# A change to a kernel

A Trainium2 kernel in raw Bass. Each change is traced through the code before it is run; then its result is given, and at the end why.

## The inputs

From the reference program:

~~~python
kernel_name = 'mk_lm_tower_d2_tok_ids768_r4_53eee7'
~~~

The reference program's inputs, by name, type and shape:

~~~text
x: int32 [16, 128]
mask_BS_i1_0: int32 [16, 128]
L0_tok_tok_table: float32 [30522, 192]
L0_tok_seg_table: float32 [2, 192]
L0_tok_pos_table: float32 [128, 192]
L0_tok_gamma: float32 [192]
L0_tok_beta: float32 [192]
L0_attn_w_norm1: float32 [192]
L0_attn_W_in: float32 [384, 192]
L0_attn_W_gate: float32 [384, 192]
L0_attn_W_xproj: float32 [128, 384]
L0_attn_W_dt: float32 [384, 96]
L0_attn_b_dt: float32 [384]
L0_attn_A_log: float32 [384, 16]
L0_attn_D_skip: float32 [384]
L0_attn_W_out: float32 [192, 384]
L0_attn_w_ffn_norm: float32 [192]
L0_attn_W_up: float32 [512, 192]
L0_attn_W_gate_ffn: float32 [512, 192]
L0_attn_W_down: float32 [192, 512]
L0_ffn_W1: float32 [8, 768, 192]
L0_ffn_b1: float32 [8, 768]
L0_ffn_W2: float32 [8, 192, 768]
L0_ffn_b2: float32 [8, 192]
L0_ffn_Wr1: float32 [192, 192]
L0_ffn_br1: float32 [192]
L0_ffn_Wr2: float32 [8, 192]
L0_ffn_br2: float32 [8]
L1_attn_c_attn_w: float32 [192, 576]
L1_attn_c_attn_b: float32 [576]
L1_attn_c_proj_w: float32 [192, 192]
L1_attn_c_proj_b: float32 [192]
L1_ffn_gate_w: float32 [16, 192]
L1_ffn_w1: float32 [16, 512, 192]
L1_ffn_w2: float32 [16, 192, 512]
L1_ffn_w3: float32 [16, 512, 192]
L1_ffn_sw1: float32 [1024, 192]
L1_ffn_sw2: float32 [192, 1024]
L1_ffn_sw3: float32 [1024, 192]
~~~

## The kernel

This version passes the check below. Parts that the changes do not touch are left out, as marked.

~~~python
from contextlib import ExitStack
import concourse.bass as bass
from concourse import mybir
F32 = mybir.dt.float32
I32 = mybir.dt.int32
BF16 = mybir.dt.bfloat16
ACT = mybir.ActivationFunctionType
ALU = mybir.AluOpType
AXX = mybir.AxisListType.X
ds = bass.ds
P = 128
B = 16
D = 192
KH = 96
CT = 4
NCH = B // CT
CN = CT * P
NST = 16
DG = 3
FF0 = 4
E0, E1 = 8, 16
EF0, EF1 = 6, 4
SF = 8
H = 12
HD = D // H
NEG = -3.0e38
LN_EPS, RMS_EPS = 1e-5, 1e-6
def blocks_needed(experts):
# ... lines 29 to 41 stand in the diff
          w_up, w_gf, w_down, w_r1, w_r2, w_qk, w_v, w_proj, w_g, w_s1, w_s3, w_s2, e0_in, e0_out, e1_in, e1_out,
          out):
    with ExitStack() as ctx:
        def sb(name, shape, dt=F32):
            return ctx.enter_context(nc.sbuf_tensor(name, shape, dt))
# ... lines 47 to 53 stand in the diff
        tok_i = sb("tok_i", [P, B], I32)
        seg_i = sb("seg_i", [P, B], I32)
        cst = sb("cst", [P, C_END])
        row = sb("row", [P, R_END])
        col = sb("col", [P, V_END])
# ... lines 59 to 78 left out
        ew_in_all = [sb(f"ew_in{k}", [P, 2048]) for k in range(2)]
# ... lines 80 to 92 left out
        arena = sb("arena", [P, 13 * 1536 + FF0 * CN])
        def part(n, words, parts=P):
            return arena[0:parts, n:n + words]
# ... lines 96 to 115 left out
        rden = part(13312, H)
        smax = part(13328, H)
        actT1 = part(17920, SF * CN).rearrange("p (f t) -> p f t", f=SF)
        xb = [part(6144 + 256 * k, D) for k in range(2)]
# ... lines 120 to 137 stand in the diff
        s_hn, s_hnT, s_xT = sem("s_hn"), sem("s_hnT"), sem("s_xT")
        s_z, s_gate, s_sig, s_zs = sem("s_z"), sem("s_gate"), sem("s_sig"), sem("s_zs")
        s_xd, s_xbc, s_dti, s_bcp, s_dt, s_spf, s_sp = [sem(n) for n in ("s_xd", "s_xbc", "s_dti", "s_bcp", "s_dt", "s_spf", "s_sp")]
        s_step, s_bch = sem("s_step"), sem("s_bch")
        s_cb, s_bfree, s_cfree = sem("s_cb"), sem("s_bfree"), sem("s_cfree")
        s_decfree, s_cbfree = sem("s_decfree"), sem("s_cbfree")
        s_dec, s_scan, s_cs, s_hc, s_sumd = sem("s_dec"), sem("s_scan"), sem("s_cs"), sem("s_hc"), sem("s_sumd")
        s_y, s_yT, s_op, s_opr = sem("s_y"), sem("s_yT"), sem("s_op"), sem("s_opr")
# ... lines 146 to 152 stand in the diff
        s_xb = [[sem(f"s_xb_{m}{k}") for k in range(2)] for m in range(2)]
        s_w1f = [[sem(f"s_w1f_{m}{k}") for k in range(2)] for m in range(2)]
        s_w2f = [[sem(f"s_w2f_{m}{k}") for k in range(2)] for m in range(2)]
        s_xbf = [[sem(f"s_xbf_{m}{k}") for k in range(2)] for m in range(2)]
        s_bt, s_bx, s_bh, s_ba, s_by, s_yb, s_bg = [[sem(f"{n}{m}") for m in range(2)] for n in ("s_bt", "s_bx", "s_bh", "s_ba", "s_by", "s_yb", "s_bg")]
        s_ybf = [[sem(f"s_ybf_{m}{k}") for k in range(2)] for m in range(2)]
        s_yo = [[sem(f"s_yo_{m}{k}") for k in range(2)] for m in range(2)]
        s_g = [sem(f"s_g{m}") for m in range(2)]
        t_xn, t_xnT, t_xT, t_qk, t_qkT, t_v, t_vr = [sem(n) for n in ("t_xn", "t_xnT", "t_xT", "t_qk", "t_qkT", "t_v", "t_vr")]
        t_s, t_ms, t_sm, t_p, t_pt, t_pT, t_o, t_or = [sem(n) for n in ("t_s", "t_ms", "t_sm", "t_p", "t_pt", "t_pT", "t_o", "t_or")]
        t_oT, t_oTs, t_pr, t_fn, t_fnT, t_fT = [sem(n) for n in ("t_oT", "t_oTs", "t_pr", "t_fn", "t_fnT", "t_fT")]
        t_rs, t_rsr, t_g, t_u, t_sl, t_act, t_dn, t_ch = [sem(n) for n in ("t_rs", "t_rsr", "t_g", "t_u", "t_sl", "t_act", "t_dn", "t_ch")]
        s_fin, s_out = sem("s_fin"), sem("s_out")
        ctx.enter_context(nc.allow_non_contiguous_dma("small vectors"))
        block = ctx.enter_context(nc.Block())
        mixed_banks = [(2, 3), (4, 5), (6, 7), (0, 0), (0, 0), (0, 0), (0, 0), (0, 1)]
        last_banks = [(0, 1), (2, 3), (4, 5)] * 2 + [(0, 1), (2, 3)]
        qk_order = (4, 5, 0, 1, 2, 3)
        @block.sync
        def _(sp):
            sp.dma_start(tok_i[:, :], tok).then_inc(s_idx, 16)
            sp.dma_start(seg_i[:, :], seg).then_inc(s_idx, 16)
# ... lines 175 to 179 left out
                     (ws1, w_s1), (ws3, w_s3), (ws2, w_s2)]
            for dst, src in small:
# ... lines 182 to 201 stand in the diff
                        sp.nop(nofuse=True)
                        sp.dma_start(ew_in[k][:, 0:n_in], t_in[ds(e[k], 1), :, :].rearrange("a p n -> (a p) n"))\
                          .then_inc(s_w1[m][k], 16)
                    for k in range(2):
                        sp.wait_ge(s_w2f[m][k], i + 1)
                        sp.nop(nofuse=True)
                        sp.dma_start(ew_out[k][:, 0:n_out], t_out[ds(e[k], 1), :, :].rearrange("a p n -> (a p) n"))\
                          .then_inc(s_w2[m][k], 16)
# ... lines 210 to 217 stand in the diff
                  .then_inc(s_out, 16)
            sp.wait_ge(s_out, NCH * 16)
        @block.gpsimd
        def _(pool):
            pool.wait_ge(s_idx, 32)
# ... lines 223 to 238 left out
            def embed_affine(c, n):
                pool.wait_ge(s_fn, c + n)
                h = h_rows[:, c * CT:(c + n) * CT, :]
                pool.tensor_tensor(h, h, spread_row(row[:, R_GAM:R_GAM + D], n), ALU.mult)
# ... lines 243 to 249 stand in the diff
                    pool.wait_ge(s_cs, n + 1)
                    pool.wait_ge(s_sumd, n + 1)
                    pool.tensor_tensor(hc[k], hid[k], bcs[:, k, 1:2, :].broadcast_to((P, DG, CN)), ALU.mult)\
                        .then_inc(s_hc, 1)
                    pool.drain().then_inc(s_cfree, 1)
                    if first and s == 6:
# ... lines 256 to 261 stand in the diff
            embed(1)
            embed_affine(0, 1)
            embed(2)
            embed_sum(1, 1)
# ... lines 266 to 281 stand in the diff
                        pool.wait_ge(s_yb[m], i * 2 + k + 1)
                        pool.nop(nofuse=True)
                        pool.dma_start(expert_rows[m][ds((i * 2 + k) * P, P), :], yb[k]).then_inc(s_yo[m][k], 16)
# ... lines 285 to 287 left out
            def gather(m, nb):
                for k in range(2):
                    pool.wait_ge(s_yo[m][k], 16 * (nb // 2))
                for c in range(NCH):
                    for t in range(c * CT, (c + 1) * CT):
                        for r, g in ((0, g1), (1, g2)):
# ... lines 294 to 301 stand in the diff
        def _(act):
            act.wait_ge(s_sm, 4 * 16)
            act.activation(neg_a, col[:, V_ALOG:V_END].rearrange("p (g s) -> p g s", g=DG), ACT.Exp).then_inc(s_neg, 1)
# ... lines 305 to 337 left out
            def scan_chunk(i, first, last):
                def keep_rows(s):
                    n = i * NST + s
                    act.wait_ge(s_cb, n + 1)
                    act.wait_ge(s_bfree, n + 1)
                    act.wait_ge(s_cfree, n + 1)
                    act.activation(bcs[:, s % 2, :, :], ps[:, 0:2, :], ACT.Copy).then_inc(s_cs, 1)
                    act.drain().then_inc(s_cbfree, 1)
                if first:
                    keep_rows(0)
                for s in range(NST):
                    k, n = s % 2, i * NST + s
                    act.wait_ge(s_decfree, n + 1)
                    for g in range(DG):
                        o = dec[k][:, g, :].rearrange("p (b t) -> p b t", b=CT)
                        t = dtT[:, g, :].rearrange("p (b t) -> p b t", b=CT)
                        act.activation(o[:, :, 1:P], t[:, :, 1:P], ACT.Exp, scale=neg_a[:, g, s:s + 1])
                    act.drain().then_inc(s_dec, 1)
                    if s + 1 < NST or not last:
                        keep_rows(s + 1)
                    if not first:
                        if s == 0:
                            take_y(i - 1)
                    if not last:
                        if s in (5, 6, 7):
                            enter_gates(i + 1, (s - 5,))
                        if s == 8:
                            enter_low(i + 1)
                        if s == 9:
                            enter_parts(i + 1)
                        if s == 12:
                            enter_exp()
                            enter_ln()
                        if s == 15:
                            take_steps(i + 1)
                    if not first:
                        if s in (10, 11):
                            leave_silu(i - 1, ((0,), (1, 2, 3))[s - 10])
                        if s == 14:
                            leave_router(i - 1)
# ... lines 378 to 388 left out
            with act.Fori(1, NCH - 1) as i:
                scan_chunk(i, False, False)
            scan_chunk(NCH - 1, False, True)
            take_y(NCH - 1)
            leave_silu(NCH - 1, range(FF0))
# ... lines 394 to 402 stand in the diff
                for k in range(2):
                    act.wait_ge(s_w2[0][k], i * 16 + 16)
                    act.wait_ge(s_bh[0], i * 2 + k + 1)
                    for f in range(EF0):
# ... lines 407 to 409 left out
            def shared_silu(i, f, banks):
                act.wait_ge(t_g, i * SF + f + 1)
                act.activation(actT1[:, f, :], ps[:, banks[f][0], :], ACT.Silu).then_inc(t_sl, 1)
            def attention_chunk(i, first):
                if not first:
                    shared_silu(i - 1, 0, mixed_banks)
                    shared_silu(i - 1, 1, mixed_banks)
                for n, f in enumerate(qk_order):
                    act.wait_ge(t_qk, i * 6 + n + 1)
                    act.activation(qkT[:, f, :], ps[:, 2 + f, :], ACT.Identity, bias=col[:, V_BQK + f:V_BQK + f + 1])\
                        .then_inc(t_qkT, 1)
                if not first:
                    shared_silu(i - 1, 2, mixed_banks)
                for t in range(CT):
                    act.wait_ge(t_sm, i * CT + t + 1)
                    act.activation(sm[t % 2], sm[t % 2], ACT.Exp, scale=HD ** -0.5)
                    act.drain().then_inc(t_p, 1)
                    if not first:
                        shared_silu(i - 1, 3 + t, mixed_banks)
                    if t >= 2:
                        act.wait_ge(t_o, i * CT + t - 1)
                    for a, bank in ((0, 6), (1, 7), (2, 6)):
                        act.wait_ge(t_pt, (i * CT + t) * 3 + a + 1)
                        act.activation(pT[t % 2][:, 4 * a:4 * a + 4, :], ps[:, bank, :].rearrange("p (h q) -> p h q", h=4), ACT.Copy)\
                            .then_inc(t_pT, 1)
                if not first:
                    shared_silu(i - 1, 7, mixed_banks)
# ... lines 437 to 450 left out
        def _(pe):
# ... lines 452 to 459 left out
                return last
# ... lines 461 to 466 stand in the diff
            def enter_in(c, g, after=None):
                m = slice(g * P, (g + 1) * P)
                if g == 0:
                    pe.wait_ge(s_xT, c + 1)
                    if after is not None:
                        pe.wait_ge(s_fT, after)
# ... lines 473 to 530 left out
            def scan_chunk(i, first, last):
# ... lines 532 to 535 left out
                for s in range(NST):
# ... lines 537 to 551 left out
                    if not last:
# ... lines 553 to 557 left out
                            enter_low(i + 1)
# ... lines 559 to 565 stand in the diff
                        if s == 10:
# ... lines 567 to 577 left out
                    for g in range(DG):
                        add = pe.matmul(ps[:, 2 + g, :], ident, hc[s % 2][:, g, :], start=False, stop=(s == NST - 1))
                    add.then_inc(s_sumd, 1)
# ... lines 581 to 583 left out
            pe.wait_ge(s_wa, 12 * 16)
# ... lines 585 to 592 left out
            scan_chunk(0, True, False)
# ... lines 594 to 611 stand in the diff
                    pe.sem_inc(s_w1f[m][k], 1)
                    pe.sem_inc(s_w2f[m][k], 1)
                n_in = fg * P
                def turn(i):
                    for k in range(2):
                        pe.wait_ge(s_xb[m][k], i * 16 + 16)
# ... lines 618 to 620 left out
                def pair(i, more):
                    for k in range(2):
                        pe.wait_ge(s_bx[m], i * 2 + k + 1)
                        pe.wait_ge(s_w1[m][k], i * 16 + 16)
                        for half in range(2 if gated else 1):
                            for f in range(fg):
                                bank = 1 + 2 * k + (half if gated else f // 4)
# ... lines 628 to 640 left out
                turn(0)
# ... lines 642 to 648 stand in the diff
                accumulate(ps[:, banks[f][0], :], [(ws1[:, k, m], xTS[:, k, :]) for k in range(2)]).then_inc(t_g, 1)
            def shared_up(i, f, banks):
                m = slice(f * P, (f + 1) * P)
                if banks[f][0] == banks[f][1]:
                    pe.wait_ge(t_sl, i * SF + f + 1)
                accumulate(ps[:, banks[f][1], :], [(ws3[:, k, m], xTS[:, k, :]) for k in range(2)]).then_inc(t_u, 1)
            def shared_down(i, bank):
                pe.wait_ge(t_act, i * SF + SF)
# ... lines 657 to 663 stand in the diff
                        shared_gate(i - 1, f, mixed_banks)
# ... lines 665 to 668 left out
                for n, f in enumerate(qk_order):
                    if not first and n == 0:
                        pe.wait_ge(t_rsr, i)
                    if not first and n in (2, 4):
                        pe.wait_ge(t_act, (i - 1) * SF + n // 2)
# ... lines 674 to 683 left out
                def scores(t):
# ... lines 685 to 709 left out
                for t in range(CT + 1):
                    if t + 1 < CT:
                        scores(t + 1)
                    if t < CT:
                        if not first:
                            pe.wait_ge(t_act, (i - 1) * SF + 3 + t)
# ... lines 716 to 727 left out
                if not first:
                    pe.wait_ge(t_act, (i - 1) * SF + 7)
                    shared_gate(i - 1, 7, mixed_banks)
                    shared_up(i - 1, 7, mixed_banks)
                pe.wait_ge(t_oTs, i + 1)
# ... lines 733 to 738 stand in the diff
                transposes(nr, 6).then_inc(t_fnT, 1)
                pe.wait_ge(t_fT, i + 1)
                for j in range(CT):
                    last = accumulate(ps[:, 6, j * E1:(j + 1) * E1], [(xTS[:, k, j * P:(j + 1) * P], wg[:, k, :]) for k in range(2)])
                last.then_inc(t_rs, 1)
# ... lines 744 to 758 stand in the diff
                shared_up(c, f, last_banks)
            pe.wait_ge(s_pos[1], 1)
            shared_down(c, 6)
            pe.wait_ge(t_ch, NCH)
            expert_blocks(1, NB1, EF1, True)
        @block.vector
        def _(ve):
# ... lines 766 to 793 left out
            def norm(dst, src, eps, rms=False, n=CT):
                moments(src, n)
                rstd(yy[:, 0:n], n, eps, rms)
                for j in range(n):
                    if rms:
                        ve.tensor_scalar(dst[:, j, :], src[:, j, :], yy[:, j:j + 1], None, ALU.mult)
                    else:
                        ve.tensor_scalar(dst[:, j, :], src[:, j, :], mv[:, j, 0:1], yy[:, j:j + 1], ALU.subtract, ALU.mult)
            def rows_of(bank):
# ... lines 803 to 809 stand in the diff
            ve.tensor_copy(sel[:, :], cst[0:KH, C_SEL:C_SEL + 32])
            for g in range(DG):
                ve.tensor_scalar(diag_d[:, g, :], ident, col[:, V_DSK + g:V_DSK + g + 1], None, ALU.mult)
# ... lines 813 to 827 left out
            def enter_scale(c):
# ... lines 829 to 831 left out
                ve.drain().then_inc(s_hn, 1)
# ... lines 833 to 837 left out
            def enter_z(c, gs):
                for g in gs:
                    ve.wait_ge(s_z, c * DG + g + 1)
                    ve.wait_ge(s_sig, c * DG + g + 1)
                    ve.tensor_tensor(zT[:, g, :], ps[:, (6, 5, 7)[g], :], tA[:, g, :], ALU.mult).then_inc(s_zs, 1)
# ... lines 843 to 876 left out
            def leave_act(c, fs):
                for f in fs:
                    ve.wait_ge(s_sl, c * FF0 + f + 1)
                    ve.tensor_tensor(actT0[:, f, :], actT0[:, f, :], ps[:, (6, 5, 7, 6)[f], :], ALU.mult).then_inc(s_act, 1)
# ... lines 881 to 894 left out
            def leave_scores(c):
                ve.wait_ge(s_sc, c + 1)
# ... lines 897 to 902 stand in the diff
                for s in range(NST):
                    k, n = s % 2, i * NST + s
                    ve.wait_ge(s_cs, n + 1)
                    ve.tensor_tensor(bxs, uT, bcs[:, k, 0:1, :].broadcast_to((P, DG, CN)), ALU.mult)
# ... lines 907 to 909 left out
                    ve.tensor_tensor_scan(hid[k].rearrange("p g t -> p (g t)"), dec[k].rearrange("p g t -> p (g t)"),
                                          bxs.rearrange("p g t -> p (g t)"), 0.0, ALU.mult, ALU.add).then_inc(s_scan, 1)
# ... lines 912 to 939 left out
                    if first:
                        if s == 7:
# ... lines 942 to 947 stand in the diff
            ve.wait_ge(s_neg, 1)
            ve.tensor_scalar(neg_a, neg_a, -1.0, None, ALU.mult)
# ... lines 950 to 957 left out
            scan_chunk(0, True, False)
# ... lines 959 to 1053 stand in the diff
                def turn(i):
                    for k in range(2):
# ... lines 1056 to 1059 left out
                def pair(i, more):
# ... lines 1061 to 1068 left out
                    for k in range(2):
# ... lines 1070 to 1073 left out
                        else:
                            last = ve.tensor_tensor(yb[k], ps[:, 5 + k, 0:D], ew_out[k][:, EF0 * D + EF0:], ALU.add)
                        last.then_inc(s_yb[m], 1)
                        ve.drain().then_inc(s_w2f[m][k], 1)
                turn(0)
# ... lines 1079 to 1085 stand in the diff
                    ve.scalar_tensor_tensor(out=dst(j), in0=g1[:, ds(t0 + j, 1), :], scalar=gate_w[:, 0, ds(t0 + j, 1)],
                                            in1=src(j), op0=ALU.mult, op1=ALU.add)
                ve.drain()
                for j in range(CT):
                    ve.scalar_tensor_tensor(out=dst(j), in0=g2[:, ds(t0 + j, 1), :], scalar=gate_w[:, 1, ds(t0 + j, 1)],
# ... lines 1091 to 1100 left out
            def shared_mul(i, f, banks):
                ve.wait_ge(t_u, i * SF + f + 1)
                ve.wait_ge(t_sl, i * SF + f + 1)
                ve.tensor_tensor(actT1[:, f, :], actT1[:, f, :], ps[:, banks[f][1], :], ALU.mult).then_inc(t_act, 1)
# ... lines 1105 to 1109 left out
            def attention_chunk(i, first, more):
                chunk = h_rows[:, ds(i * CT, CT), :]
                if not first:
                    shared_mul(i - 1, 0, mixed_banks)
                    shared_mul(i - 1, 1, mixed_banks)
                ve.wait_ge(t_xnT, i + 1)
                ve.tensor_copy(xT[:, :, :], ps[0:KH, 0:2, :])
                ve.drain().then_inc(t_xT, 1)
# ... lines 1118 to 1123 stand in the diff
                                     ps[:, b, 0:2 * D].rearrange("p (t h d) -> p t h d", t=2, h=H),
                                     row[:, R_BV:R_BV + D].rearrange("p (a h d) -> p a h d", a=1, h=H).broadcast_to((P, 2, H, HD)),
                                     ALU.add)
# ... lines 1127 to 1162 left out
                ve.tensor_tensor(rows, rows, rows_of(4), ALU.add)
                ve.drain()
                norm(nr, chunk, LN_EPS)
                ve.drain().then_inc(t_fn, 1)
# ... lines 1167 to 1187 stand in the diff
            expert_rows_out(1, NB1, True)
            with ve.Fori(0, NCH) as i:
                ve.wait_ge(s_g[1], i * (2 * CT * 16) + 2 * CT * 16)
                hr = lambda j: h_rows[:, ds(i * CT + j, 1), :]
                add_experts(1, hr, hr, i * CT)
                ve.drain().then_inc(s_fin, 1)
def kernel(**inputs):
# ... lines 1195 to 1211 left out
    c[:, C_ONE:C_ONE + P] = 1
    c[:, C_CAUSAL:C_CAUSAL + P] = np.where(i[:, None] >= i, 0, NEG)
    for r in range(3):
        c[32 * r:32 * r + 32, C_SEL:C_SEL + 32] = np.eye(32)
# ... lines 1216 to 1222 stand in the diff
        o = np.zeros((w.shape[0], H, 32), w.dtype)
        o[:, :, :HD] = w.reshape(w.shape[0], H, HD)
# ... lines 1225 to 1231 left out
    e0_in = np.stack([halves(w.T).reshape(KH, -1) for w in a["L0_ffn_W1"]])
    e0_out = np.stack([np.concatenate([groups(w2.T).reshape(P, -1), columns(b1, P), np.broadcast_to(b2, (P, D))], 1)
                       for w2, b1, b2 in zip(a["L0_ffn_W2"], a["L0_ffn_b1"], a["L0_ffn_b2"])])
    e1_in = np.stack([np.concatenate([halves(w1.T).reshape(KH, -1), halves(w3.T).reshape(KH, -1)], 1)
                      for w1, w3 in zip(a["L1_ffn_w1"], a["L1_ffn_w3"])])
    e1_out = np.stack([groups(w2.T).reshape(P, -1) for w2 in a["L1_ffn_w2"]])
    named = dict(
# ... lines 1239 to 1247 left out
        e0_in=e0_in, e0_out=e0_out, e1_in=e1_in, e1_out=e1_out)
# ... lines 1249 to 1255 left out
~~~

## The check

Each version is built for the chip and then run in the instruction-level simulator with its race detector on. The run must end, and the outputs must be finite and agree with the reference within bounds. A version can fail by a data race, a semaphore race, a deadlock, NaN or inf, wrong values, a read of memory that it has not written, or a refusal by the build. The simulator fills memory that was never written with NaN and refuses most reads of bytes that still belong to an earlier tile. The race detector takes semaphore waits and drains, with what follows from them, as order. Queue order serves between TensorE's matmuls and transposes, except in the row-tile case below; on another engine it does not order a compute instruction's write after an earlier compute instruction's read, whatever the distance. It also counts as data races, when nothing orders them, two engines on one PSUM bank and 32-partition quadrant, reads included; two matmuls from different row tiles of one tiling mode into one bank and quadrant; and two Pool instructions in which different Q7 cores both read or both write the same 16 partitions, the cores being counted from each operand's start partition. A wait on an engine's compute instruction covers its earlier compute instructions. Most reads of SBUF or PSUM bytes last written under another tensor's name are refused, padding included.

## Change 1, to the kernel above

~~~diff
--- before.py
+++ after.py
@@ -29,13 +29,14 @@
     n = 2 * B * P // P + experts - 1
     return n + n % 2
 NB0, NB1 = blocks_needed(E0), blocks_needed(E1)
+REG = (B + 1) * P
 C_ID, C_TRI, C_ONE, C_CAUSAL = 0, 128, 256, 384
 C_SEL = 512
 C_REV = C_SEL + 32
 C_THR = C_REV + 16
 C_BLK = C_THR + 16
-C_RES = C_BLK + NB1
-C_END = C_RES + 256
+C_REG = C_BLK + NB1
+C_END = C_REG + E1
 R_GAM, R_BET, R_BV, R_BP, R_BR2, R_END = 0, D, 2 * D, 3 * D, 4 * D, 4 * D + E0
 V_N1, V_NF, V_BR1, V_BDT, V_DSK, V_BQK, V_ALOG, V_END = 0, 2, 4, 6, 9, 12, 18, 18 + DG * NST
 def tower(nc, tok, seg, tok_tab, seg_tab, pos_tab, consts, rows, cols, w_in, w_gate, w_xdt, w_xbc, w_dt, w_out,
@@ -47,7 +48,7 @@
         def sem(name):
             return ctx.enter_context(nc.semaphore(name))
         ps = ctx.enter_context(nc.psum_tensor("ps", [P, 8, 512], F32))
-        sorted_rows = [nc.dram_tensor(f"sorted{n}", (nb * P, D), F32, kind="Internal").ap() for n, nb in ((0, NB0), (1, NB1))]
+        sorted_rows = [nc.dram_tensor(f"sorted{n}", (ne * REG + P, D), F32, kind="Internal").ap() for n, ne in ((0, E0), (1, E1))]
         expert_rows = [nc.dram_tensor(f"expert{n}", (nb * P, D), F32, kind="Internal").ap() for n, nb in ((0, NB0), (1, NB1))]
         h_rows = sb("h_rows", [P, B, D])
         x_rows = sb("x_rows", [P, B, D])
@@ -120,18 +121,26 @@
         xbT = [part(6656 + 256 * k, 2 * P, KH).rearrange("p (k t) -> p k t", k=2) for k in range(2)]
         hbT = [part(7168 + 768 * k, EF0 * P).rearrange("p (f t) -> p f t", f=EF0) for k in range(2)]
         yb = [part(8704 + 256 * k, D) for k in range(2)]
-        NR = 256
-        def rt(n, words=NR):
-            return part(9216 + NR * n, words)
         sc1 = sb("sc1", [P, B, E1])
         sc0 = sc1[:, :, 0:E0]
+        hot_all = [sb(f"hot{r}", [P, B * E1]) for r in range(2)]
+        row_f = sb("row_f", [P, 2, B])
+        row_i = sb("row_i", [P, 2, B], I32)
+        seen_all = sb("seen", [P, E1])
+        best = sb("best", [P, 2, B])
         gate_w = sb("gate_w", [P, 2, B])
         pos_i = sb("pos_i", [P, 2, B], I32)
         eid = sb("eid", [1, NB1], I32)
-        zero = ew_in_all[1][:, 0:768]
+        rid = sb("rid", [1, NB1], I32)
+        zid = sb("zid", [1, E1], I32)
+        zero = sb("zero", [P, D])
+        def rt(n, words=256):
+            return ew_in_all[1][:, 256 * n:256 * n + words]
+        def tiles_by(words, t0, nt, ne):
+            return words[:, t0 * ne:(t0 + nt) * ne].rearrange("p (t e) -> p t e", e=ne)
         ident = cst[:, C_ID:C_ID + P]
         bproj_b = row[:, R_BP:R_BP + D].rearrange("p (a d) -> p a d", a=1).broadcast_to((P, CT, D))
-        s_idx, s_sm, s_wa, s_wb, s_zero, s_zz = sem("s_idx"), sem("s_sm"), sem("s_wa"), sem("s_wb"), sem("s_zero"), sem("s_zz")
+        s_idx, s_sm, s_wa, s_wb = sem("s_idx"), sem("s_sm"), sem("s_wa"), sem("s_wb")
         s_emb = [sem(f"s_emb{c}") for c in range(NCH)]
         s_cst, s_neg = sem("s_cst"), sem("s_neg")
         s_fsum, s_fn, s_femb = sem("s_fsum"), sem("s_fn"), sem("s_femb")
@@ -146,7 +155,8 @@
         s_hf, s_hfT, s_fT = sem("s_hf"), sem("s_hfT"), sem("s_fT")
         s_gu, s_sl, s_act, s_dn = sem("s_gu"), sem("s_sl"), sem("s_act"), sem("s_dn")
         s_xn, s_xnT, s_rT, s_r1, s_hr, s_sc, s_ch = [sem(n) for n in ("s_xn", "s_xnT", "s_rT", "s_r1", "s_hr", "s_sc", "s_ch")]
-        s_mask, s_rank, s_dl, s_ex, s_pos = [[sem(f"{n}{m}") for m in range(2)] for n in ("s_mask", "s_rank", "s_dl", "s_ex", "s_pos")]
+        s_mask, s_rank, s_row, s_tot, s_dl, s_ex, s_pos, s_zero = [[sem(f"{n}{m}") for m in range(2)] for n in
+                                                                    ("s_mask", "s_rank", "s_row", "s_tot", "s_dl", "s_ex", "s_pos", "s_zero")]
         s_scat = [sem(f"s_scat{m}") for m in range(2)]
         s_w1 = [[sem(f"s_w1_{m}{k}") for k in range(2)] for m in range(2)]
         s_w2 = [[sem(f"s_w2_{m}{k}") for k in range(2)] for m in range(2)]
@@ -182,20 +192,20 @@
                 sp.dma_start(dst, src).then_inc(s_sm, 16)
             for dst, src in first:
                 sp.dma_start(dst, src).then_inc(s_wa, 16)
-            sp.wait_ge(s_zz, 1)
-            sp.wait_ge(s_hn, 1)
-            for m, nb in ((0, NB0), (1, NB1)):
-                dst = sorted_rows[m].rearrange("(p n c) d -> p n (c d)", p=P, c=4)
-                sp.dma_start(dst, zero.rearrange("p (a c) -> p a c", a=1).broadcast_to((P, nb // 4, 768)))\
-                  .then_inc(s_zero, 16)
-            def expert_loads(m, nb, t_in, t_out, n_in, n_out):
+            def expert_loads(m, ne, nb, t_in, t_out, n_in, n_out):
                 sp.wait_ge(s_pos[m], 1)
-                sp.wait_ge(s_scat[m], 32 * 16)
+                sp.dma_start(sorted_rows[m][ne * REG:ne * REG + P, :], zero[:, :]).then_inc(s_zero[m], 16)
+                with sp.Fori(0, ne) as e:
+                    r = sp.value_load(zid[0:1, ds(e, 1)], min_val=0, max_val=ne * REG - P)
+                    sp.dma_start(sorted_rows[m][ds(r, P), :], zero[:, :]).then_inc(s_zero[m], 16)
+                sp.wait_ge(s_scat[m], 2 * B * 16)
+                sp.wait_ge(s_zero[m], (ne + 1) * 16)
                 with sp.Fori(0, nb // 2) as i:
                     for k in range(2):
                         sp.wait_ge(s_xbf[m][k], i + 1)
                         sp.nop(nofuse=True)
-                        sp.dma_start(xb[k], sorted_rows[m][ds((i * 2 + k) * P, P), :]).then_inc(s_xb[m][k], 16)
+                        r = sp.value_load(rid[0:1, ds(i * 2 + k, 1)], min_val=0, max_val=ne * REG)
+                        sp.dma_start(xb[k], sorted_rows[m][ds(r, P), :]).then_inc(s_xb[m][k], 16)
                     e = [sp.value_load(eid[0:1, ds(i * 2 + k, 1)], min_val=0, max_val=t_in.shape[0] - 1) for k in range(2)]
                     for k in range(2):
                         sp.wait_ge(s_w1f[m][k], i + 1)
@@ -210,8 +220,8 @@
             sp.wait_ge(s_ch, NCH)
             for dst, src in later:
                 sp.dma_start(dst, src).then_inc(s_wb, 16)
-            expert_loads(0, NB0, e0_in, e0_out, 2 * EF0 * P, EF0 * D + EF0 + D)
-            expert_loads(1, NB1, e1_in, e1_out, 4 * EF1 * P, EF1 * D)
+            expert_loads(0, E0, NB0, e0_in, e0_out, 2 * EF0 * P, EF0 * D + EF0 + D)
+            expert_loads(1, E1, NB1, e1_in, e1_out, 4 * EF1 * P, EF1 * D)
             for c in range(NCH):
                 sp.wait_ge(s_fin, c + 1)
                 sp.dma_start(out[c * CT:(c + 1) * CT].rearrange("t p d -> p t d"), h_rows[:, c * CT:(c + 1) * CT, :])\
@@ -243,7 +253,13 @@
                 pool.drain()
                 pool.tensor_tensor(h, h, spread_row(row[:, R_BET:R_BET + D], n), ALU.add)
                 pool.drain().then_inc(s_femb, n)
-            def scan_chunk(i, first):
+            def scatter(m, n, t0, nt):
+                pool.wait_ge(s_row[m], n)
+                for t in range(t0, t0 + nt):
+                    for r in range(2):
+                        pool.indirect_dma_start(sorted_rows[m], bass.IndirectOffsetOnAxis(row_i[:, r, t:t + 1], 0),
+                                                x_rows[:, t, :], None).then_inc(s_scat[m], 16)
+            def scan_chunk(i, first, last):
                 for s in range(NST):
                     k, n = s % 2, i * NST + s
                     pool.wait_ge(s_scan, n + 1)
@@ -256,6 +272,8 @@
                         embed_sum(2, 2)
                     if first and s == 8:
                         embed_affine(2, 2)
+                    if last and s in (8, 9, 10, 11):
+                        scatter(0, 1, 2 * (s - 8), 2)
             embed(0)
             pool.wait_ge(s_sm, 4 * 16)
             embed_sum(0, 1)
@@ -266,16 +284,10 @@
             embed(3)
             embed_affine(1, 1)
             pool.sem_inc(s_cfree, 2)
-            scan_chunk(0, True)
-            with pool.Fori(1, NCH) as i:
-                scan_chunk(i, False)
-            def scatter(m):
-                pool.wait_ge(s_zero, 32)
-                pool.wait_ge(s_pos[m], 1)
-                for t in range(B):
-                    for r in range(2):
-                        pool.indirect_dma_start(sorted_rows[m], bass.IndirectOffsetOnAxis(pos_i[:, r, t:t + 1], 0),
-                                                x_rows[:, t, :], None).then_inc(s_scat[m], 16)
+            scan_chunk(0, True, False)
+            with pool.Fori(1, NCH - 1) as i:
+                scan_chunk(i, False, False)
+            scan_chunk(NCH - 1, False, True)
             def store_blocks(m, nb):
                 with pool.Fori(0, nb // 2) as i:
                     for k in range(2):
@@ -294,8 +306,9 @@
                             pool.indirect_dma_start(g[:, t, :], None, expert_rows[m],
                                                     bass.IndirectOffsetOnAxis(pos_i[:, r, t:t + 1], 0)).then_inc(s_g[m], 16)
                     pool.wait_ge(s_g[m], (c + 1) * 2 * CT * 16)
-            for m, nb in ((0, NB0), (1, NB1)):
-                scatter(m)
+            for m, nb, parts in ((0, NB0, ((2, 8, 4), (3, 12, 4))), (1, NB1, ((1, 0, 12), (2, 12, 4)))):
+                for n, t0, nt in parts:
+                    scatter(m, n, t0, nt)
                 store_blocks(m, nb)
                 gather(m, nb)
         @block.scalar
@@ -394,9 +407,9 @@
             leave_router(NCH - 1)
             def route_exp(m, ne):
                 act.wait_ge(s_dl[m], 1)
-                act.activation(rt(5, B), rt(4, B), ACT.Exp)
+                act.activation(rt(3, B), rt(2, B), ACT.Exp)
                 if m:
-                    act.activation(rt(7, B * ne), rt(6, B * ne), ACT.Exp)
+                    act.activation(rt(5, B * ne), rt(4, B * ne), ACT.Exp)
                 act.drain().then_inc(s_ex[m], 1)
             route_exp(0, E0)
             with act.Fori(0, NB0 // 2) as i:
@@ -461,6 +474,14 @@
             def row_slot(bank, j):
                 return ps[:, bank + j // 2, (j % 2) * D:(j % 2 + 1) * D]
             pe.wait_ge(s_sm, 4 * 16)
+            def route_ranks(m, ne, n, nt, bank):
+                pe.wait_ge(s_mask[m], n)
+                pe.matmul(ps[:, bank, 0:nt * ne], cst[:, C_ONE:C_ONE + P], rt(2, nt * ne), start=True, stop=False)
+                pe.matmul(ps[:, bank, 0:nt * ne], cst[:, C_TRI:C_TRI + P], rt(1, nt * ne), start=False, stop=True)\
+                    .then_inc(s_rank[m], 1)
+            def route_totals(m, ne, bank):
+                pe.matmul(ps[:, bank, 0:ne], cst[:, C_ONE:C_ONE + P], seen_all[:, 0:ne], start=True, stop=True)\
+                    .then_inc(s_tot[m], 1)
             def enter_turn(c):
                 pe.wait_ge(s_hn, c + 1)
                 transposes(nrF, 5).then_inc(s_hnT, 1)
@@ -559,7 +580,11 @@
                         if s == 8:
                             enter_steps(i + 1)
                     if not first:
+                        if s == 5 and last:
+                            route_ranks(0, E0, 1, 2 * CT, 7)
                         if s == 9:
+                            if last:
+                                pe.wait_ge(s_row[0], 1)
                             if not last:
                                 pe.wait_ge(s_spf, i + 2)
                             leave_mlp(i - 1, 0)
@@ -594,18 +619,17 @@
             with pe.Fori(1, NCH - 1) as i:
                 scan_chunk(i, False, False)
             scan_chunk(NCH - 1, False, True)
+            pe.wait_ge(s_ch, NCH - 1)
+            route_ranks(0, E0, 2, CT, 7)
             leave_out(NCH - 1)
             leave_turn(NCH - 1)
+            pe.wait_ge(s_row[0], 2)
             for f in range(FF0):
                 leave_mlp(NCH - 1, f)
             leave_down(NCH - 1)
             leave_turn_again(NCH - 1)
             leave_router(NCH - 1)
             leave_scores(NCH - 1)
-            def route_counts(m, ne):
-                pe.wait_ge(s_mask[m], 1)
-                pe.matmul(ps[:, 6, 0:B * ne], cst[:, C_TRI:C_TRI + P], rt(2, B * ne), start=True, stop=True)
-                pe.matmul(ps[:, 7, 0:B * ne], cst[:, C_ONE:C_ONE + P], rt(2, B * ne), start=True, stop=True).then_inc(s_rank[m], 1)
             def expert_blocks(m, nb, fg, gated):
                 for k in range(2):
                     pe.sem_inc(s_xbf[m][k], 1)
@@ -642,7 +666,8 @@
                 with pe.Fori(0, nb // 2 - 1) as i:
                     pair(i, True)
                 pair(nb // 2 - 1, False)
-            route_counts(0, E0)
+            route_ranks(0, E0, 3, CT, 6)
+            route_totals(0, E0, 5)
             expert_blocks(0, NB0, EF0, False)
             def shared_gate(i, f, banks):
                 m = slice(f * P, (f + 1) * P)
@@ -657,7 +682,7 @@
                 for j in range(CT):
                     last = accumulate(row_slot(bank, j), [(actT1[:, f, j * P:(j + 1) * P], ws2[:, f, :]) for f in range(SF)])
                 last.then_inc(t_dn, 1)
-            def attention_chunk(i, first):
+            def attention_chunk(i, first, last):
                 if not first:
                     pe.wait_ge(t_fT, i)
                     for f in range(2):
@@ -733,6 +758,9 @@
                 for j in range(CT):
                     last = accumulate(row_slot(4, j), [(xT[:, k, j * P:(j + 1) * P], wproj[:, k, :]) for k in range(2)])
                 last.then_inc(t_pr, 1)
+                if last:
+                    pe.wait_ge(t_act, (i - 1) * SF + SF)
+                    route_ranks(1, E1, 1, (NCH - 1) * CT, 0)
                 if not first:
                     shared_down(i - 1, 2)
                 pe.wait_ge(t_fn, i + 1)
@@ -744,15 +772,18 @@
                 if not first:
                     pe.wait_ge(t_ch, i)
             pe.wait_ge(s_wb, 6 * 16)
-            attention_chunk(0, True)
-            with pe.Fori(1, NCH) as i:
-                attention_chunk(i, False)
+            attention_chunk(0, True, False)
+            with pe.Fori(1, NCH - 1) as i:
+                attention_chunk(i, False, False)
+            attention_chunk(NCH - 1, False, True)
             c = NCH - 1
+            pe.wait_ge(s_row[1], 1)
             for f in range(3):
                 shared_gate(c, f, last_banks)
                 shared_up(c, f, last_banks)
             pe.wait_ge(t_rsr, NCH)
-            route_counts(1, E1)
+            route_ranks(1, E1, 2, CT, 6)
+            route_totals(1, E1, 7)
             for f in range(3, SF):
                 pe.wait_ge(t_act, c * SF + f - 2)
                 shared_gate(c, f, last_banks)
@@ -803,7 +834,8 @@
                 return ps[:, bank:bank + 2, 0:2 * D].rearrange("p b (j d) -> p b j d", j=2)
             def quad(t):
                 return t[:, :, :].rearrange("p (b j) d -> p b j d", b=2)
-            ve.memset(zero, 0.0).then_inc(s_zz, 1)
+            ve.memset(zero[:, :], 0.0)
+            ve.memset(seen_all[:, :], 0.0)
             for k in range(2):
                 ve.memset(dec[k].rearrange("p g (b t) -> p (g b) t", b=CT)[:, :, 0:1], 0.0)
             ve.wait_ge(s_sm, 4 * 16)
@@ -897,6 +929,116 @@
                 ve.tensor_tensor(sc0[:, ds(c * CT, CT), :], ps[:, 7, 0:CT * E0].rearrange("p (j e) -> p j e", e=E0),
                                  row[:, R_BR2:R_BR2 + E0].rearrange("p (a e) -> p a e", a=1).broadcast_to((P, CT, E0)), ALU.add)
                 ve.drain().then_inc(s_ch, 1)
+            def route_picks(m, ne, t0, nt):
+                sc = sc1[:, t0:t0 + nt, 0:ne]
+                hot = [tiles_by(h[:, :], t0, nt, ne) for h in hot_all]
+                tmp, rest, before = [tiles_by(rt(n), 0, nt, ne) for n in (0, 3, 2)]
+                both = tiles_by(rt(1), 0, nt, ne)
+                key = rt(4, nt)
+                rev = cst[:, C_REV:C_REV + ne].rearrange("p (a e) -> p a e", a=1).broadcast_to((P, nt, ne))
+                def per_tile(ap):
+                    return ap.rearrange("p (t a) -> p t a", a=1).broadcast_to((P, nt, ne))
+                for r, scores in ((0, sc), (1, rest)):
+                    top = best[:, r, t0:t0 + nt]
+                    ve.tensor_reduce(top, scores, AXX, ALU.max)
+                    ve.drain()
+                    ve.tensor_tensor(tmp, scores, per_tile(top), ALU.is_equal)
+                    ve.drain()
+                    ve.tensor_tensor(tmp, tmp, rev, ALU.mult)
+                    ve.drain()
+                    ve.tensor_reduce(key, tmp, AXX, ALU.max)
+                    ve.drain()
+                    ve.tensor_tensor(hot[r], tmp, per_tile(key), ALU.is_equal)
+                    ve.drain()
+                    if r == 0:
+                        ve.scalar_tensor_tensor(out=rest, in0=hot[0], scalar=NEG, in1=sc, op0=ALU.mult, op1=ALU.add)
+                        ve.drain()
+                ve.tensor_tensor(both, hot[0], hot[1], ALU.add)
+                ve.tensor_copy(before[:, 0, :], seen_all[:, 0:ne])
+                ve.drain()
+                for t in range(nt):
+                    after = before[:, t + 1, :] if t + 1 < nt else seen_all[:, 0:ne]
+                    ve.tensor_tensor(after, before[:, t, :], both[:, t, :], ALU.add)
+                    ve.drain()
+                ve.drain().then_inc(s_mask[m], 1)
+            def route_places(m, ne, n, t0, nt, bank):
+                ve.wait_ge(s_rank[m], n)
+                where = tiles_by(rt(0), 0, nt, ne)
+                first = cst[:, C_REG:C_REG + ne].rearrange("p (a e) -> p a e", a=1).broadcast_to((P, nt, ne))
+                ve.tensor_tensor(where, ps[:, bank, 0:nt * ne].rearrange("p (t e) -> p t e", e=ne), first, ALU.add)
+                ve.drain()
+                for r in range(2):
+                    ve.tensor_tensor(tiles_by(rt(3 + r), 0, nt, ne), where, tiles_by(hot_all[r][:, :], t0, nt, ne), ALU.mult)
+                ve.drain()
+                for r in range(2):
+                    ve.tensor_reduce(row_f[:, r, t0:t0 + nt], tiles_by(rt(3 + r), 0, nt, ne), AXX, ALU.add)
+                ve.drain()
+                ve.tensor_copy(row_i[:, :, t0:t0 + nt], row_f[:, :, t0:t0 + nt])
+                ve.drain().then_inc(s_row[m], 1)
+            def route_blocks(m, ne, nb, bank):
+                ve.wait_ge(s_tot[m], 1)
+                total, blocks, last, shift = rt(0, ne), rt(3, ne), rt(4, ne), rt(5, ne)
+                over = rt(6, ne * B).rearrange("p (e t) -> p e t", e=ne)
+                ve.tensor_copy(total, ps[:, bank, 0:ne])
+                ve.drain()
+                ve.tensor_tensor(over, total.rearrange("p (e a) -> p e a", a=1).broadcast_to((P, ne, B)),
+                                 cst[:, C_THR:C_THR + B].rearrange("p (a t) -> p a t", a=1).broadcast_to((P, ne, B)), ALU.is_gt)
+                ve.tensor_tensor(zid[:, 0:ne], total[0:1, :], cst[0:1, C_REG:C_REG + ne], ALU.add)
+                ve.drain()
+                ve.tensor_reduce(blocks, over, AXX, ALU.add)
+                ve.drain()
+                ve.tensor_tensor_scan(last, cst[:, C_ONE:C_ONE + ne], blocks, 0.0, ALU.mult, ALU.add)
+                ve.drain()
+                past, theirs = [arena[0:1, n:n + nb * ne].rearrange("p (b e) -> p b e", e=ne) for n in (15360, 16384)]
+                num, done = [arena[0:1, n:n + nb] for n in (17408, 17472)]
+                block = cst[0:1, C_BLK:C_BLK + nb]
+                ve.tensor_tensor(past, last[0:1, :].rearrange("p (a e) -> p a e", a=1).broadcast_to((1, nb, ne)),
+                                 block.rearrange("p (b a) -> p b a", a=1).broadcast_to((1, nb, ne)), ALU.is_le)
+                ve.drain()
+                ve.tensor_tensor(theirs, past, blocks[0:1, :].rearrange("p (a e) -> p a e", a=1).broadcast_to((1, nb, ne)), ALU.mult)
+                ve.tensor_reduce(num, past, AXX, ALU.add)
+                ve.drain()
+                ve.tensor_reduce(done, theirs, AXX, ALU.add)
+                ve.tensor_scalar(eid[:, 0:nb], num, float(ne - 1), None, ALU.min)
+                ve.drain()
+                ve.tensor_tensor(done, block, done, ALU.subtract)
+                ve.tensor_scalar(num, num, float(REG), None, ALU.mult)
+                ve.drain()
+                ve.scalar_tensor_tensor(out=num, in0=done, scalar=float(P), in1=num, op0=ALU.mult, op1=ALU.add)
+                ve.drain()
+                ve.tensor_scalar(rid[:, 0:nb], num, float(ne * REG), None, ALU.min)
+                ve.drain()
+                ve.tensor_tensor(shift, last, blocks, ALU.subtract)
+                ve.drain()
+                ve.scalar_tensor_tensor(out=shift, in0=shift, scalar=float(P), in1=cst[:, C_REG:C_REG + ne],
+                                        op0=ALU.mult, op1=ALU.subtract)
+                ve.drain()
+                moved = tiles_by(rt(6), 0, B, ne)
+                for r in range(2):
+                    ve.tensor_tensor(moved, tiles_by(hot_all[r][:, :], 0, B, ne),
+                                     shift.rearrange("p (a e) -> p a e", a=1).broadcast_to((P, B, ne)), ALU.mult)
+                    ve.drain()
+                    ve.tensor_reduce(rt(7, B), moved, AXX, ALU.add)
+                    ve.drain()
+                    ve.tensor_tensor(pos_i[:, r, :], rt(7, B), row_f[:, r, :], ALU.add)
+                    ve.drain()
+            def route_weights(m, ne):
+                first, second = best[:, 0, :], best[:, 1, :]
+                ve.tensor_tensor(rt(2, B), second, first, ALU.subtract)
+                if m:
+                    ve.tensor_tensor(tiles_by(rt(4), 0, B, ne), sc1[:, :, :],
+                                     first.rearrange("p (t a) -> p t a", a=1).broadcast_to((P, B, ne)), ALU.subtract)
+                ve.drain().then_inc(s_dl[m], 1)
+                ve.wait_ge(s_ex[m], 1)
+                if m:
+                    ve.tensor_reduce(rt(6, B), tiles_by(rt(5), 0, B, ne), AXX, ALU.add)
+                else:
+                    ve.tensor_scalar(rt(6, B), rt(3, B), 1.0, None, ALU.add)
+                ve.drain()
+                ve.reciprocal(gate_w[:, 0, :], rt(6, B))
+                ve.drain()
+                ve.tensor_tensor(gate_w[:, 1, :], gate_w[:, 0, :], rt(3, B), ALU.mult)
+                ve.drain().then_inc(s_pos[m], 1)
             def scan_chunk(i, first, last):
                 ve.tensor_tensor(uT, dtN, zT, ALU.mult)
                 ve.drain()
@@ -942,6 +1084,11 @@
                             embed_norm(2, 2)
                         if s == 10:
                             embed_rows(2, 2)
+                    if last:
+                        if s == 4:
+                            route_picks(0, E0, 0, 2 * CT)
+                        if s == 6:
+                            route_places(0, E0, 1, 0, 2 * CT, 7)
             embed_norm(0, 1)
             embed_rows(0, 1)
             enter_scale(0)
@@ -959,95 +1106,18 @@
             with ve.Fori(1, NCH - 1) as i:
                 scan_chunk(i, False, False)
             scan_chunk(NCH - 1, False, True)
+            route_picks(0, E0, 2 * CT, CT)
             leave_rows(NCH - 1)
+            route_places(0, E0, 2, 2 * CT, CT, 7)
             leave_xT(NCH - 1)
             leave_act(NCH - 1, range(FF0))
             leave_norm(NCH - 1)
             leave_rT(NCH - 1)
             leave_scores(NCH - 1)
-            def route(m, ne, nb, sc, meanwhile=None):
-                def te(n):
-                    return rt(n, B * ne).rearrange("p (t e) -> p t e", t=B)
-                def et(n):
-                    return rt(n, B * ne).rearrange("p (e t) -> p e t", e=ne)
-                def per_tile(ap):
-                    return ap.rearrange("p (t a) -> p t a", a=1).broadcast_to((P, B, ne))
-                rev = cst[:, C_REV:C_REV + ne].rearrange("p (a e) -> p a e", a=1).broadcast_to((P, B, ne))
-                one, two, both, tmp = te(0), te(1), te(2), te(3)
-                m1, m2, km = rt(8, B), rt(9, B), rt(10, B)
-                def pick(hot, scores, best):
-                    ve.tensor_reduce(best, scores, AXX, ALU.max)
-                    ve.drain()
-                    ve.tensor_tensor(tmp, scores, per_tile(best), ALU.is_equal)
-                    ve.drain()
-                    ve.tensor_tensor(tmp, tmp, rev, ALU.mult)
-                    ve.drain()
-                    ve.tensor_reduce(km, tmp, AXX, ALU.max)
-                    ve.drain()
-                    ve.tensor_tensor(hot, tmp, per_tile(km), ALU.is_equal)
-                    ve.drain()
-                pick(one, sc[:, :, :], m1)
-                rest = te(11)
-                ve.scalar_tensor_tensor(out=rest, in0=one, scalar=NEG, in1=sc[:, :, :], op0=ALU.mult, op1=ALU.add)
-                ve.drain()
-                pick(two, rest, m2)
-                ve.tensor_tensor(both, one, two, ALU.add)
-                ve.drain().then_inc(s_mask[m], 1)
-                ve.tensor_tensor(rt(4, B), m2, m1, ALU.subtract)
-                if m:
-                    ve.tensor_tensor(te(6), sc[:, :, :], per_tile(m1), ALU.subtract)
-                ve.drain().then_inc(s_dl[m], 1)
-                if meanwhile:
-                    meanwhile()
-                ve.wait_ge(s_rank[m], 1)
-                ve.tensor_copy(et(12), ps[:, 7, 0:B * ne].rearrange("p (t e) -> p e t", e=ne))
-                ve.drain()
-                ve.tensor_tensor_scan(rt(13, B * ne), cst[:, C_RES:C_RES + B * ne], rt(12, B * ne), 0.0, ALU.mult, ALU.add)
-                ve.drain()
-                total = et(13)[:, :, B - 1:B].broadcast_to((P, ne, B))
-                ve.tensor_tensor(et(14), total, cst[:, C_THR:C_THR + B].rearrange("p (a t) -> p a t", a=1)
-                                 .broadcast_to((P, ne, B)), ALU.is_gt)
-                ve.tensor_tensor(rt(12, B * ne), rt(13, B * ne), rt(12, B * ne), ALU.subtract)
-                ve.drain()
-                blocks, last, start = rt(15, ne), rt(16, ne), rt(17, ne)
-                ve.tensor_reduce(blocks, et(14), AXX, ALU.add)
-                ve.drain()
-                ve.tensor_tensor_scan(last, cst[:, C_ONE:C_ONE + ne], blocks, 0.0, ALU.mult, ALU.add)
-                ve.drain()
-                ve.tensor_tensor(start, last, blocks, ALU.subtract)
-                ve.drain()
-                ve.scalar_tensor_tensor(out=et(12), in0=start.rearrange("p (e a) -> p e a", a=1).broadcast_to((P, ne, B)),
-                                        scalar=float(P), in1=et(12), op0=ALU.mult, op1=ALU.add)
-                ve.drain()
-                where = rt(12, B * ne).rearrange("p (e t) -> p t e", e=ne)
-                ve.tensor_tensor(te(14), where, ps[:, 6, 0:B * ne].rearrange("p (t e) -> p t e", e=ne), ALU.add)
-                ve.drain()
-                for r, hot in ((0, one), (1, two)):
-                    ve.tensor_tensor(tmp, te(14), hot, ALU.mult)
-                    ve.drain()
-                    ve.tensor_reduce(km, tmp, AXX, ALU.add)
-                    ve.drain()
-                    ve.tensor_copy(pos_i[:, r, :], km)
-                    ve.drain()
-                past = arena[0:1, 15360:15360 + nb * ne].rearrange("p (b e) -> p b e", e=ne)
-                ve.tensor_tensor(past, last[0:1, :].rearrange("p (a e) -> p a e", a=1).broadcast_to((1, nb, ne)),
-                                 cst[0:1, C_BLK:C_BLK + nb].rearrange("p (b a) -> p b a", a=1).broadcast_to((1, nb, ne)), ALU.is_le)
-                ve.drain()
-                num = rt(18, nb)[0:1, :]
-                ve.tensor_reduce(num, past, AXX, ALU.add)
-                ve.drain()
-                ve.tensor_scalar(eid[:, 0:nb], num, float(ne - 1), None, ALU.min)
-                ve.drain().then_inc(s_pos[m], 1)
-                ve.wait_ge(s_ex[m], 1)
-                if m:
-                    ve.tensor_reduce(rt(19, B), te(7), AXX, ALU.add)
-                else:
-                    ve.tensor_scalar(rt(19, B), rt(5, B), 1.0, None, ALU.add)
-                ve.drain()
-                ve.reciprocal(gate_w[:, 0, :], rt(19, B))
-                ve.drain()
-                ve.tensor_tensor(gate_w[:, 1, :], gate_w[:, 0, :], rt(5, B), ALU.mult)
-                ve.drain()
+            route_picks(0, E0, 3 * CT, CT)
+            route_places(0, E0, 3, 3 * CT, CT, 6)
+            route_blocks(0, E0, NB0, 5)
+            route_weights(0, E0)
             def expert_rows_out(m, nb, gated):
                 for k in range(2):
                     ve.sem_inc(s_ybf[m][k], 1)
@@ -1079,7 +1149,6 @@
                 with ve.Fori(0, nb // 2 - 1) as i:
                     pair(i, True)
                 pair(nb // 2 - 1, False)
-            route(0, E0, NB0, sc0)
             expert_rows_out(0, NB0, False)
             def add_experts(m, dst, src, t0):
                 for j in range(CT):
@@ -1118,6 +1187,8 @@
                 ve.tensor_tensor(chunk, chunk, bproj_b, ALU.add)
                 if more:
                     joined(i + 1)
+                else:
+                    route_picks(1, E1, 0, (NCH - 1) * CT)
                 ve.wait_ge(t_v, i + 1)
                 for b in range(2):
                     ve.tensor_tensor(vr[:, 2 * b:2 * b + 2, :, 0:HD],
@@ -1167,21 +1238,26 @@
                 ve.tensor_copy(x_rows[:, ds(i * CT, CT), :], nr[:, :, :])
                 if not first:
                     shared_rows(i - 1, 2)
+                if not more:
+                    route_places(1, E1, 1, 0, (NCH - 1) * CT, 0)
                 ve.wait_ge(t_fnT, i + 1)
                 ve.tensor_copy(xTS[:, :, :], ps[0:KH, 6:8, :])
                 ve.drain().then_inc(t_fT, 1)
                 ve.wait_ge(t_rs, i + 1)
                 ve.tensor_copy(sc1[:, ds(i * CT, CT), :], ps[:, 6, 0:CT * E1].rearrange("p (j e) -> p j e", e=E1))
                 ve.drain().then_inc(t_rsr, 1)
+            ve.memset(seen_all[:, :], 0.0)
             joined(0)
             attention_chunk(0, True, True)
             with ve.Fori(1, NCH - 1) as i:
                 attention_chunk(i, False, True)
             attention_chunk(NCH - 1, False, False)
-            def first_three():
-                for f in range(3):
-                    shared_mul(NCH - 1, f, last_banks)
-            route(1, E1, NB1, sc1, first_three)
+            route_picks(1, E1, (NCH - 1) * CT, CT)
+            for f in range(3):
+                shared_mul(NCH - 1, f, last_banks)
+            route_places(1, E1, 2, (NCH - 1) * CT, CT, 6)
+            route_blocks(1, E1, NB1, 7)
+            route_weights(1, E1)
             for f in range(3, SF):
                 shared_mul(NCH - 1, f, last_banks)
             shared_rows(NCH - 1, 6)
@@ -1216,7 +1292,7 @@
     c[:, C_REV:C_REV + 16] = 16 - np.arange(16)
     c[:, C_THR:C_THR + B] = P * np.arange(B)
     c[:, C_BLK:C_BLK + NB1] = np.arange(NB1)
-    c[:, C_RES:C_RES + 256] = np.arange(256) % B != 0
+    c[:, C_REG:C_REG + E1] = REG * np.arange(E1)
     rows = np.concatenate([a["L0_tok_gamma"], a["L0_tok_beta"], a["L1_attn_c_attn_b"][2 * D:], a["L1_attn_c_proj_b"],
                            a["L0_ffn_br2"]])[None]
     def strips(w):
~~~

### Trace

1. Hunks in order.
- Constants: `REG = (B + 1) * P` = 2176; `C_REG` (E1 words) replaces `C_RES` (256).
- DRAM: `sorted_rows` becomes `(ne * REG + P, D)`.
- SBUF: `rt` moves from `arena` to `ew_in_all[1]`, eight slots of 256; new `hot`, `row_f`, `row_i`, `seen`, `best`, `rid`, `zid`, `zero`.
- Semaphores: `s_zz` goes; `s_row`, `s_tot` and a paired `s_zero` arrive.
- SP: zeroing follows `s_pos`; block loads go through `rid`.
- Pool: scatter by `row_i` in parts, the last scan peeled.
- ACT: other `rt` slots.
- PE: `route_ranks` (banks 7, 7, 6 for m=0; 0, 6 for m=1) and `route_totals` (5, 7).
- Vector: `route` splits into picks, places, blocks, weights.
- Host: `c[:, C_REG...] = REG * np.arange(E1)`.

2. Are rows read from `sorted_rows` always written? Expert e's rows are e·2176 to e·2176+total−1. An expert takes each of 2048 tokens at most once, so total ≤ 2048. `zid = total + C_REG` starts 128 zero rows there; the highest start for m=0 is 7·2176+2048 = 17280 = 8·2176−128, exactly `max_val=ne * REG - P`. The blocks number ceil(total/128), so the last block overruns by at most 127 rows, all zeroed.

3. Does `rid` name the right block? `past` counts experts with `last` ≤ b, and `done` sums their blocks: num·2176 + (b−done)·128. With blocks 2, 0, 1: b=0 gives 0; b=1 gives 128; b=2 gives num=2, done=2, row 4352. An unused b has num=ne, so the `min` clips to ne·REG, the P rows zeroed first. In-place use of `num` follows the drain after `eid` is written.

4. Zero DMAs and scatters run unordered; do they overlap? Scatter rows lie below start+total and zero rows begin at it, inside the same 2176. Scatters themselves take distinct ranks. The loads wait `s_scat` at 512 and `s_zero` at (ne+1)·16. Scatter counts: for m=0 16 DMAs in the scan, then 8 and 8; for m=1 24 and 8. Each makes 32·16 = 512. `zero` is memset before `s_pos`.

5. Ranks. `before[0]` copies `seen_all`; each next tile adds `both`; the last sum goes to `seen_all`, with drains between. PE adds ONE·`rt(2)` and TRI·`rt(1)` in one group, start=True then False: earlier tiles plus the exclusive rank, as TRI served before. Largest width is 12·16 = 192 columns of a 512-column bank. `seen_all` is zeroed again before layer 1, after vector met `s_tot[0]`.

6. Reuse of `rt`. The next picks write `rt(1)` and `rt(2)` only after places waited `s_rank`, so PE is through. In `route_blocks`, `over` and `moved` share `rt(6)`, 256 words, with a drain and two scans between. ACT writes `rt(3)`, `rt(5)` after `s_dl`, when `blocks` and `shift` are drained. The DMA into `ew_in_all[1]` waits `s_pos`, now after `s_ex`. Layer 1's picks come after the first layer's expert pairs. `rt` keeps the tensor's own name. Other uses of `ew_in_all` in the left-out declarations do not show.

7. Last scan, by trips. At s=4 vector picks tiles 0–7, whose `leave_scores` ran in scans 1 and 2. At s=5 PE waits `s_mask` 1 and writes bank 7. At s=6 vector waits `s_rank` 1, reads bank 7, raises `s_row`. At s=8 Pool waits `s_row` 1. PE goes on to `leave_mlp` at s=9 after `s_row` 1. Nothing here depends on a later vector step. Whether PE touches bank 7 at s=6–8 is in left-out lines.

8. After the scan: PE waits `s_ch` ≥ 3, so vector's read of bank 7 for chunk 2 is over, and `s_mask` 2. It then does `leave_out` and `leave_turn`, and waits `s_row` 2 before `leave_mlp` reaches bank 7. Vector does picks, `leave_rows`, places: no cycle. The third part uses bank 6 after `leave_scores(3)`, totals bank 5; vector reads 6 while PE may write 5, different banks. `expert_blocks` needs blocks loaded after `s_pos`.

9. Layer 1, last chunk i=3. Picks cover tiles 0–11, whose scores were stored in chunks 0–2. PE waits `t_act` (i−1)·8+8 = 24, so the shared readers of bank 0 are done, then writes bank 0. `shared_down(i - 1, 2)` uses 2 and 3, the transposes 6 and 7. Vector reads bank 0 in places, and PE waits `s_row[1]` 1 before `shared_gate` writes bank 0 again. The added `t_act` wait is no new cycle: `shared_down` waits the same value next.

10. Tail of layer 1. Vector: picks, three `shared_mul`, places (`s_rank` 2), blocks (`s_tot`), weights. PE: three gates and ups in banks 0–5 without waiting on vector's products, `t_rsr`, ranks in 6, totals in 7. Remaining gates use banks 0–5, and `shared_down(c, 6)` waits `s_pos[1]`. No vector-PE cycle.

11. Does the moved `s_dl` trap ACT? It formerly came before `first_three`; now it follows three `shared_mul`, each waiting `t_sl`. If ACT called `route_exp(1, ...)` before its first three silus, both would block. If ACT does three silus first, as PE's order suggests, it is free. ACT's tail lines are left out, so this remains open.

12. `pos_i`: `shift` = start·128 − C_REG, added to `row_f`, gives the compact row for `expert_rows`. Gathers follow `s_yo`, which depends on work after `s_pos`. `gate_w` comes from `best` as before.

13. Arena scratch: `theirs` spans 16384–17151 for nb=48, ne=16, and `num`, `done` end at 17520, below `actT1` at 17920. Other parts there are in left-out lines. `xTS[:, :, :]`, still read by the shared gates, is indexed as the separately allocated tensors are. Semaphores grow by four. SBUF grows about 2.5 KiB net; no total can be formed.

14. Operands: places and blocks take one PSUM input each; one-partition work starts at partition 0 on both inputs, as the Trainium skill asks for two SBUF inputs in one quadrant. `row_i` is drained before `s_row`.

15. Weighing: no printed line fails. The riskiest new access is the overlap of zeroing with scatter, closed by `zid = total + C_REG` with the two waits before the loads. The remaining doubt is ACT's unseen order around `s_dl`, which would hang, and unseen bank 7 and arena use. The forecast is a pass.

Verdict before the run: it passes the check (chance of passing: 70 in 100).

### Result

The version deadlocked.

~~~text
DeadlockException: Deadlock detected!
simulate(): machine quiescent with 42 timeline(s) still parked — deadlock:
  core 0 I-1010: parked on SemWait { wait: SyncWait { sync_type: semaphore, id: 162, ant_name: Some("s_row1"), wait_mode: sem_ge_imm, wait_value: Some(1), wait_reg: None }, receive_overhead_ns: 8 }
  core 0 I-2018: parked on SemWait { wait: SyncWait { sync_type: semaphore, id: 246, ant_name: Some("t_g"), wait_mode: sem_ge_reg, wait_value: None, wait_reg: Some("Activation_tmp_2015") }, receive_overhead_ns: 8 }
  core 0 I-210: parked on SemWait { wait: SyncWait { sync_type: semaphore, id: 170, ant_name: Some("s_pos1"), wait_mode: sem_ge_imm, wait_value: Some(1), wait_reg: None }, receive_overhead_ns: 0 }
  core 0 I-3401: parked on SemWait { wait: SyncWait { sync_type: semaphore, id: 158, ant_name: Some("s_mask1"), wait_mode: sem_ge_imm, wait_value: Some(1), wait_reg: None }, receive_overhead_ns: 29 }
[cut]
~~~

## Trying a fix

PE waits for `s_mask1` ≥ 1, ACT for `t_g` at a count in a register, SP for `s_pos1` ≥ 1; `s_row1` ≥ 1 is likely Pool's in `scatter`. The list is cut. In PE's `attention_chunk`, the projection assigns `last = accumulate(...)`, which overwrites the new parameter. The added `if last:` then tests an instruction, which is always true, so chunk 0 also gets `route_ranks(1, E1, 1, ...)`. There the `t_act` wait is for (0−1)·8+8 = 0 and passes, but `s_mask1` is first raised by vector's `route_picks` in chunk 3. PE therefore never reaches chunk 1's gates, ACT's first silu lacks `t_g`, and vector cannot reach chunk 3. The repair has to test the flag passed in; renaming the parameter keeps the ranks in chunk 3 alone.

~~~diff
--- before.py
+++ after.py
@@ -683,5 +683,5 @@
                     last = accumulate(row_slot(bank, j), [(actT1[:, f, j * P:(j + 1) * P], ws2[:, f, :]) for f in range(SF)])
                 last.then_inc(t_dn, 1)
-            def attention_chunk(i, first, last):
+            def attention_chunk(i, first, final):
                 if not first:
                     pe.wait_ge(t_fT, i)
@@ -759,5 +759,5 @@
                     last = accumulate(row_slot(4, j), [(xT[:, k, j * P:(j + 1) * P], wproj[:, k, :]) for k in range(2)])
                 last.then_inc(t_pr, 1)
-                if last:
+                if final:
                     pe.wait_ge(t_act, (i - 1) * SF + SF)
                     route_ranks(1, E1, 1, (NCH - 1) * CT, 0)
~~~

The three calls pass the flag by position, and nothing printed assigns `final`, so only chunk 3 waits for `s_mask1` and writes bank 0. By then vector's `route_picks` precedes the work PE needs for the projection, so no cycle is left there. No count or space changes. The deadlock may have hidden a second fault: ACT's unprinted order of `route_exp(1, ...)` and the first three silus, or unprinted uses of scratch. A pass is the likelier outcome. Chance of passing: 82 in 100.

The patched version passed the check.

The pass confirms that the overwritten flag caused the deadlock, and that the ACT order, bank 7 and scratch left open did not fail the check; the patched version was not run on a chip. The rename cures the fault, adds no wait and gives up nothing of the change. The forecast's "only chunk 3 waits for `s_mask1`" is false: `route_ranks(1, E1, 2, CT, 6)` after the chunks waits for it too, at 2. Its "writes bank 0" holds only for the added ranks: `shared_gate(i - 1, 7, mixed_banks)` writes bank 0 in chunks 1 and 2 as well.

## Why change 1 failed

The rule is Python's rebinding of a local name, visible in the code: a parameter holds the caller's flag only until the body assigns that name. Before the change the signature was `attention_chunk(i, first)`, so `last` held nothing but the instruction for `then_inc`, and the layer 1 counts came after all chunks. A chip would hang too; the Trainium skill's page "Debugging Trainium Hangs" lists unsatisfiable semaphore waits as a cause.

The trace in hindsight. Step 9 went wrong. It took "Layer 1, last chunk i=3", computed `t_act` = 24 and ruled out a cycle, assuming that the guard confines the block to that chunk. No earlier chunk was traced, and the value of `last` at the test was not checked, though `last.then_inc(t_pr, 1)` is printed directly above `if last:` in the same hunk.

Step 10's "No vector-PE cycle" concerns a tail that the PE never reaches in the failing version. Step 15's "no printed line fails" is false. Step 6 miscounts: `route_blocks` has one `tensor_tensor_scan` between `over` and `moved`, not two, though the drains there still order the reuse of `rt(6)`.

Step 11's open doubt about `s_dl` is not this failure. The patched version keeps the placement of `s_dl` and passes, so that doubt did not materialise.

To carry over. When a change adds a flag parameter to a function that builds instructions, check every assignment to that name between the signature and the test. Then trace the new block in the first chunk as well as in the one it is meant for.
